# Rank-stage rework: odd pair masks on ScalarE, earlier weight folding, split input loads, scratch moved, and new release conditions for the main pass

A Trainium2 kernel in raw Bass, reviewed for correctness before it was run.

## The reference

~~~python
import numpy as np
import jax
import jax.numpy as jnp
def _softmax(x, axis=-1):
    return jax.nn.softmax(x, axis=axis)
def _gelu(x):
    return jax.nn.gelu(x, approximate=True)
def _silu(x):
    return jax.nn.silu(x)
def _sigmoid(x):
    return jax.nn.sigmoid(x)
def _layernorm(x, axis=-1, eps=1e-05):
    m = jnp.mean(x, axis=axis, keepdims=True)
    v = jnp.var(x, axis=axis, keepdims=True)
    return (x - m) / jnp.sqrt(v + eps)
def _scatter_add(tgt, idx, src, axis=0):
    return tgt.at[idx].add(src)
def _segment_sum(src, seg, n):
    return jax.ops.segment_sum(src, seg, n)
kernel_name = 'mk_gnn_resnorm_d2_gnn_r8_81a827'
def setup_inputs(seed: int=0):
    np.random.seed(seed)
    _w = jnp.asarray
    def _rec_inputs():
        import jax
        import jax.numpy as jnp
        _gk = jax.random.key(seed)
        x = -0.000202 + 1 * jax.random.normal(jax.random.fold_in(_gk, 1), (6250, 128), jnp.float32)
        src = jax.random.randint(jax.random.fold_in(_gk, 2), (100000,), 0, 6250, jnp.int32)
        dst = jax.random.randint(jax.random.fold_in(_gk, 3), (100000,), 0, 6250, jnp.int32)
        _o = jnp.argsort(dst, stable=True)
        src = src[_o]
        dst = dst[_o]
        edge_attr_128 = -8.62073e-06 + 0.999901 * jax.random.normal(jax.random.fold_in(_gk, 12), (100000, 128), jnp.float32)
        edge_type_100 = jax.random.randint(jax.random.fold_in(_gk, 14), (100000,), 0, 100, jnp.int32)
        return (x, src, dst, edge_attr_128, edge_type_100)
    x, src, dst, edge_attr_128, edge_type_100 = _rec_inputs()
    def _L0_gnn_setup():
        import jax, jax.numpy as jnp
        import numpy as np
        N_NODES, N_EDGES = (6250, 31250)
        IN_FEAT, OUT_FEAT, NUM_RELS, NUM_HEADS = (128, 128, 100, 4)
        key = jax.random.key(seed)
        ks = jax.random.split(key, 7)
        h = jax.random.normal(ks[0], (N_NODES, OUT_FEAT), dtype=jnp.float32)
        e = jax.random.normal(ks[1], (N_EDGES, IN_FEAT), dtype=jnp.float32)
        fc_w = jax.random.normal(ks[2], (NUM_HEADS * OUT_FEAT, IN_FEAT), dtype=jnp.float32) * 0.05
        attn = jax.random.normal(ks[3], (NUM_RELS, NUM_HEADS, OUT_FEAT), dtype=jnp.float32) * 0.05
        rel = jax.random.randint(ks[4], (N_EDGES,), 0, NUM_RELS, dtype=jnp.int64)
        src = jax.random.randint(ks[5], (N_EDGES,), 0, N_NODES, dtype=jnp.int64)
        dst = jax.random.randint(ks[6], (N_EDGES,), 0, N_NODES, dtype=jnp.int64)
        return {'h': h, 'e': e, 'fc_w': fc_w, 'attn': attn, 'rel': rel, 'src': src, 'dst': dst}
    _L0_gnn_all = _L0_gnn_setup()
    _L0_gnn_in = {k: v for k, v in _L0_gnn_all.items() if k in ('fc_w', 'attn')}
    del _L0_gnn_all
    def _L1_gnn_setup():
        import jax, jax.numpy as jnp
        import numpy as np
        N_NODES = 6250
        N_EDGES = 200000
        D = 128
        NEG_SLOPE = 0.01
        key = jax.random.key(seed)
        ks = jax.random.split(key, 8)
        features = jax.random.normal(ks[0], (N_NODES, D), dtype=jnp.float32)
        edge_index = jax.random.randint(ks[1], (2, N_EDGES), 0, N_NODES, dtype=jnp.int64)
        W = jax.random.normal(ks[2], (D, D), dtype=jnp.float32) * (1.0 / np.sqrt(D))
        b = jax.random.normal(ks[3], (D,), dtype=jnp.float32) * 0.01
        a1_w = jax.random.normal(ks[4], (D,), dtype=jnp.float32) * (1.0 / np.sqrt(D))
        a1_b = jax.random.normal(ks[5], (1,), dtype=jnp.float32) * 0.01
        a2_w = jax.random.normal(ks[6], (D,), dtype=jnp.float32) * (1.0 / np.sqrt(D))
        a2_b = jax.random.normal(ks[7], (1,), dtype=jnp.float32) * 0.01
        return {'features': features, 'edge_index': edge_index, 'W': W, 'b': b, 'a1_w': a1_w, 'a1_b': a1_b, 'a2_w': a2_w, 'a2_b': a2_b}
    _L1_gnn_all = _L1_gnn_setup()
    _L1_gnn_in = {k: v for k, v in _L1_gnn_all.items() if k in ('W', 'b', 'a1_w', 'a1_b', 'a2_w', 'a2_b')}
    del _L1_gnn_all
    return {'x': x, 'src': src, 'dst': dst, 'edge_attr_128': edge_attr_128, 'edge_type_100': edge_type_100, 'L0_gnn_fc_w': _L0_gnn_in['fc_w'], 'L0_gnn_attn': _L0_gnn_in['attn'], 'L1_gnn_W': _L1_gnn_in['W'], 'L1_gnn_b': _L1_gnn_in['b'], 'L1_gnn_a1_w': _L1_gnn_in['a1_w'], 'L1_gnn_a1_b': _L1_gnn_in['a1_b'], 'L1_gnn_a2_w': _L1_gnn_in['a2_w'], 'L1_gnn_a2_b': _L1_gnn_in['a2_b']}
def reference(x, src, dst, edge_attr_128, edge_type_100, L0_gnn_fc_w, L0_gnn_attn, L1_gnn_W, L1_gnn_b, L1_gnn_a1_w, L1_gnn_a1_b, L1_gnn_a2_w, L1_gnn_a2_b):
    import jax
    import jax.numpy as jnp
    def _L0_gnn_ref(h, e, fc_w, attn, rel, src, dst):
        import jax, jax.numpy as jnp
        import numpy as np
        N_NODES, N_EDGES = (6250, 31250)
        IN_FEAT, OUT_FEAT, NUM_RELS, NUM_HEADS = (128, 128, 100, 4)
        num_heads, out_feat = (attn.shape[1], attn.shape[2])
        f = (e @ fc_w.T).reshape(-1, num_heads, out_feat)
        w = attn[rel]
        feat = jnp.sum(jax.nn.leaky_relu(w * f, negative_slope=0.2), axis=1)
        msg = h[src] + feat
        return jax.ops.segment_sum(msg, dst, num_segments=h.shape[0])
    def _L1_gnn_ref(features, edge_index, W, b, a1_w, a1_b, a2_w, a2_b):
        import jax, jax.numpy as jnp
        import numpy as np
        N_NODES = 6250
        N_EDGES = 200000
        D = 128
        NEG_SLOPE = 0.01
        n = features.shape[0]
        h = features @ W.T + b
        s1 = h @ a1_w + a1_b[0]
        s2 = h @ a2_w + a2_b[0]
        src = edge_index[0]
        dst = edge_index[1]
        e = s1[src] + s2[dst]
        e = jnp.where(e >= 0, e, NEG_SLOPE * e)
        m = jax.ops.segment_max(e, src, num_segments=n)
        ex = jnp.exp(e - m[src])
        denom = jax.ops.segment_sum(ex, src, num_segments=n)
        att = ex / denom[src]
        out = jax.ops.segment_sum(att[:, None] * h[dst], src, num_segments=n)
        return out
    edge_index = jnp.stack([src, dst])
    x = _layernorm(x + _L0_gnn_ref(x, edge_attr_128, L0_gnn_fc_w, L0_gnn_attn, edge_type_100, src, dst), axis=-1)
    x = _layernorm(x + _L1_gnn_ref(x, edge_index, L1_gnn_W, L1_gnn_b, L1_gnn_a1_w, L1_gnn_a1_b, L1_gnn_a2_w, L1_gnn_a2_b), axis=-1)
    return x
_drawn_inputs = setup_inputs
def setup_inputs(seed=0):
    import zlib
    import numpy as np
    out = dict(_drawn_inputs(seed))
    spreads = {}
    factors = {'L1_gnn_b': 5.977}
    for name, (base, spread) in spreads.items():
        noise = np.random.default_rng([zlib.crc32(name.encode()), seed]).standard_normal(out[name].shape)
        drawn = base * np.exp(spread * noise) if base else spread * noise
        out[name] = jnp.asarray(drawn.astype(out[name].dtype))
    for name, factor in factors.items():
        out[name] = (out[name] * factor).astype(out[name].dtype)
    return out
~~~

## The kernel before

This version passed the check below.

Parts that the change does not touch are left out, as marked.

~~~python
from contextlib import ExitStack
import concourse.bass as bass
from concourse import mybir
ALU = mybir.AluOpType
ACT = mybir.ActivationFunctionType
AX = mybir.AxisListType
F32 = mybir.dt.float32
BF16 = mybir.dt.bfloat16
I32 = mybir.dt.int32
U16 = mybir.dt.uint16
F16 = mybir.dt.float16
P = 128
N = 6250
E = 100000
NP = P * -(-N // P)
BN = 122
BMUL, BSHIFT = 2149, 18
NS = -(-N // BN)
NX = NS * BN
NLAST = N - (NS - 1) * BN
PMAIN = 112
CHUNKS = [(q, min(q + 8, NS)) for q in range(0, NS, 8)]
EARLY = 32
RUNS = [(0, EARLY)] + [c for c in CHUNKS if c[0] >= EARLY]
BY_DVE = [q for q in range(NS) if (q % 4 == 3 if q < EARLY else q % 2 == 1)]
BY_ACT = [q for q in range(NS) if q not in BY_DVE]
HC = 4
HCHUNKS = NS // HC
TG = 4
GE = TG * P
G0 = 4 * -(-E // (4 * GE))
EP = G0 * GE
T0 = G0 * TG
HALF = T0 // 2
# ... lines 35 to 37 left out
W = 64
NREL, NH = 100, 4
D4 = NH * P
SLOTS = 4
S1 = 8
LAG = 5
AHEAD = 5
D1 = 4
HROW = P + 2
HX = P + 3
OROW = P + 1
BIG = 1.0e30
SLOPE0, SLOPE1, EPS = 0.2, 0.01, 1e-5
J = 32
PARTS3 = 3
RSLOTS = 4
RLAG = 3
CH = -(-T1 // P)
TS = CH * P * P
TRASH = 2 * TS
MAX_PASSES = max(-(-NP // W), GE // J)
PASS_IN = 16 * TG * G0 // SLOTS
PASS_SC = 16 * G0 // SLOTS
PAIR_BITS = 10
def build(nc, x, x_t, e, src_pg, dst_pg, dst_g, rel_g, fcT, attn, WT, Wn, b, a1, a1b, a2, a2b, out):
    with ExitStack() as ctx:
        def sb(name, shape, dt=F32):
            return ctx.enter_context(nc.sbuf_tensor(name, shape, dt))
        def sem(name):
            return ctx.enter_context(nc.semaphore(name))
        def sems(name, n):
            return [sem(f"{name}{i}") for i in range(n)]
        base_dram = nc.dram_tensor("base_dram", (2, G0), I32).ap()
        table = nc.dram_tensor("sorted_edges", (TRASH + NS * J, 1), F32).ap()
        h_dram = nc.dram_tensor("h_rows", (NX, HROW), F32).ap()
        loc_dram = nc.dram_tensor("sorted_sources", (TS // GE, GE), BF16).ap()
# ... lines 74 to 76 left out
        iota_col = sb("iota_col", [P, 1])
        neg_col = sb("neg_col", [P, 1])
        ident = sb("ident", [P, P])
        ident_b = sb("ident_b", [P, P], BF16)
        tri = sb("tri", [P, P])
        tri_b = sb("tri_b", [P, P], BF16)
        tri_high = sb("tri_high", [P, P], BF16)
        pair_col = sb("pair_col", [P, NS // 2], BF16)
        odd_b = sb("odd_b", [P, T0], BF16)
        sel = sb("sel", [P, 2 * NS - 1], BF16)
        ones = sb("ones", [P, P])
        neg_big = sb("neg_big", [P, 1])
        eps_col = sb("eps_col", [P, 1])
        fc_sb = sb("fc_sb", [P, D4])
        at_p = sb("at_p", [NREL, 3, D4], BF16)
        w_out = sb("w_out", [P, P])
        wt_sb = sb("wt_sb", [P, HX])
        b_rep = sb("b_rep", [P, HX])
        a_rep = sb("a_rep", [P, 2, P])
        a_col = sb("a_col", [P, 2])
# ... lines 97 to 202 left out
        both = z_flat[:, 0:CH * P].bitcast(I32)
        msg_flat = msg[:, :, :, :].rearrange("p s u k -> p (s u k)")
        blk_f, live = [msg_flat[:, j * G1:(j + 1) * G1] for j in range(2)]
        ge = msg_flat[0:NS, 2 * G1:3 * G1]
        s1_parts = msg_flat[:, TG * HROW:TG * HROW + 2 * G1].bitcast(BF16)[:, 0:G1 * PARTS3].rearrange(
            "p (g c) -> p g c", c=PARTS3)
        before = accT[0:NS, 2 * GE:2 * GE + T0]
        before_v = before.rearrange("b (g u) -> b g u", u=TG)
        cum_v = cum.rearrange("b (g u) -> b g u", u=TG)
        bk_b = e_sb[:, 0, :, :].rearrange("p u k -> p (u k)").bitcast(BF16)[:, 0:T0]
        off = e_sb[:, 1, :, :].rearrange("p u k -> p (u k)").bitcast(F16)[:, 0:T0]
        pair_b = z[:, 1, :, :].rearrange("p a k -> p (a k)").bitcast(BF16)[:, 0:T0]
        in_pair = [y_high.bitcast(BF16)[:, j * T0:(j + 1) * T0] for j in range(2)]
        low_f, high_f = z_flat[:, 0:T0], y_high[:, 0:T0]
        low_i, high_i, pair_i = low_f.bitcast(I32), high_f.bitcast(I32), y_flat[:, 0:T0].bitcast(I32)
        one_row = xg[0:NS, :, :, :].rearrange("p s u k -> p (s u k)")[:, 0:T0]
        FP = [ctx.enter_context(nc.psum_tensor(f"FP{i}", [P, 2, 512], F32)) for i in range(2)]
        WP = [ctx.enter_context(nc.psum_tensor(f"WP{i}", [P, 512], F32)) for i in range(2)]
        def turned(q):
            return FP[q // HC % 2][0:BN, 0, q % HC * P:(q % HC + 1) * P]
        def h_raw(q):
            bank = (FP[q // HC % 2][0:BN, 1, :], WP[q // HC % 2][0:BN, :])[q % HC // 2]
            return bank[:, q % 2 * HX:(q % 2 + 1) * HX]
        EPS_T = ctx.enter_context(nc.psum_tensor("EP", [P, 512], F32))
        AP_ = ctx.enter_context(nc.psum_tensor("AP", [P, 512], F32))
        def rows_of(k):
            return FP[k % 2][:, 0, :]
        def back_of(k):
            return (EPS_T[:, 0:2 * TG * PARTS3], FP[0][:, 1, 0:2 * TG * PARTS3])[k % 2]
        def sums_of(k):
            return (AP_[:, 0:OROW], FP[1][:, 1, 0:OROW])[k % 2]
        s_load = sem("s_load")
        xt_in = sem("xt_in")
        acc_free = sem("acc_free")
        acc_zero = sem("acc_zero")
        s_wcen = sem("s_wcen")
        s_wcc = sem("s_wcc")
        o_zero = sem("o_zero")
        s_iota = sem("s_iota")
        dve_step = sem("dve_step")
        s_const = sem("s_const")
        s_basew = sem("s_basew")
# ... lines 245 to 254 left out
        s_blk = sem("s_blk")
        s_rank = sem("s_rank")
        s_wa = sem("s_wa")
        s_wac = sem("s_wac")
        n_rs = sem("n_rs")
        fin_act = sem("fin_act")
        fin_dve = sem("fin_dve")
        s_picked = sem("s_picked")
        s_member = sem("s_member")
        s_pk = sem("s_pk")
        e_in = sems("e_in", SLOTS)
        rel_in = sems("rel_in", 2)
        xg_in = sems("xg_in", SLOTS)
        sc_in = sems("sc_in", SLOTS)
        s_long = sem("s_long")
        s_longd = sem("s_longd")
        s_bconst = sem("s_bconst")
        boh_ready = sem("boh_ready")
        joh_ready = sem("joh_ready")
# ... lines 274 to 344 left out
        pr_ready = sem("pr_ready")
        sm_read = sem("sm_read")
        spots_ready = sem("spots_ready")
        h_scaled = sem("h_scaled")
        step_done = sem("step_done")
        st_ready = sem("st_ready")
        n_avg = sem("n_avg")
        n_stat = sem("n_stat")
        s_out = sem("s_out")
        NLOADS = 14
        def pass_count(eng):
            eng.wait_ge(s_passes, 1)
            return eng.value_load(passes[0:1, 0:1], min_val=1, max_val=MAX_PASSES)
        def group_count(eng):
            eng.wait_ge(s_count, 1)
            return eng.value_load(more_groups[0:1, 0:1], min_val=0, max_val=G1 - G1_LEAST)
        def meet(eng, p):
            eng.sem_inc(pass_end, 1)
            eng.wait_ge(pass_go, p + 1)
            eng.sem_inc(meet_turn, 1)
        block = ctx.enter_context(nc.Block())
        @block.sync
        def _(sp):
            sp.dma_start(src_i[:, :], src_pg).then_inc(s_load, 16)
            sp.dma_start(dst_win[:, :, :], dst_g.rearrange("(p j k) -> p j k", j=2, k=GE)).then_inc(s_load, 16)
            sp.dma_start(dst_i[:, :], dst_pg).then_inc(s_load, 16)
            sp.dma_start(fc_sb[:, :], fcT).then_inc(s_load, 16)
            sp.dma_start(at_f[:, :], attn).then_inc(s_load, 16)
            sp.dma_start(wt_sb[:, 0:P], WT).then_inc(s_load, 16)
            sp.dma_start(w_out[:, :], Wn).then_inc(s_load, 16)
            for rep, row in ((b_rep[:, 0:P], b), (a_rep[:, 0, :], a2), (a_rep[:, 1, :], a1)):
                sp.dma_start(rep, row.rearrange("(o k) -> o k", o=1).to_broadcast([P, P])).then_inc(s_load, 16)
            for j, (col, bias) in enumerate(((a2, a2b), (a1, a1b))):
                sp.dma_start(a_col[:, j:j + 1], col.rearrange("(k o) -> k o", o=1)).then_inc(s_load, 16)
                sp.dma_start(ab_rep[:, j:j + 1],
                             bias.rearrange("(o k) -> o k", o=1).to_broadcast([P, 1])).then_inc(s_load, 16)
            sp.wait_ge(s_basef, 1)
            sp.dma_start(base_dram.rearrange("c (p j) -> p c j", j=2), bas_f[:, :, :]).then_inc(s_basew, 16)
            sp.wait_ge(s_basew, 16)
            sp.dma_start(win_rep[:, :, :].rearrange("p c g -> p (c g)"),
                         base_dram.rearrange("(o c) g -> o (c g)", o=1).to_broadcast([P, 2 * G0])
                         ).then_inc(s_baser, 16)
            sp.wait_ge(s_fillm, 1)
            sp.dma_start(table[0:TRASH, :].rearrange("(c p r) k -> p c (r k)", p=P, r=D4),
                         zero.rearrange("p (o r) -> p o r", o=1).to_broadcast([P, TRASH // (P * D4), D4])
                         ).then_inc(s_filled, 16)
            sp.wait_ge(acc_free, 1)
            sp.dma_start(accT[:, 0:N], x_t).then_inc(xt_in, 16)
            sp.wait_ge(s_pk, 1)
            def group(g, k, lead):
                if not lead:
                    sp.wait_ge(f_done, 2 * (g - SLOTS + 1))
                sp.dma_start(e_sb[:, k % SLOTS, :, :],
                             e[bass.ds(g * P, P), :].rearrange("p (u k) -> p u k", u=TG)).then_inc(e_in[k % SLOTS], 16)
                if k >= 2 or not lead:
                    sp.wait_ge(rel_absd, g - 1)
                sp.dma_start(rel_sb[:, k % 2, :],
                             rel_g[bass.ds(g, 1), :].to_broadcast([NREL, GE])).then_inc(rel_in[k % 2], 16)
            with sp.Fori(0, pass_count(sp)) as p:
                for k in range(SLOTS):
# ... lines 405 to 418 left out
            def sources(g, k, lead):
                if not lead:
                    sp.wait_ge(mT_ready, g - RSLOTS + 1)
                sp.dma_start(loc_row[:, k % RSLOTS, :],
                             loc_dram[bass.ds(g, 1), :].to_broadcast([P, GE])).then_inc(loc_in[k % RSLOTS], 16)
            for c in range(HCHUNKS):
                sp.wait_ge(n_hb, HC * (c + 1))
# ... lines 426 to 509 left out
                full = min(q1, NS - 1)
                pool.wait_ge(fin_act, sum(q < q1 for q in BY_ACT))
                pool.wait_ge(fin_dve, sum(q < q1 for q in BY_DVE))
                pool.dma_start(out[q0 * BN:full * BN, :].rearrange("(b p) k -> p b k", p=BN)[PMAIN:BN, :, :],
                               xn[PMAIN:BN, q0:full, :]).then_inc(out_small, 16)
            pool.wait_ge(out_small, 16 * len(CHUNKS))
        @block.scalar
        def _(act):
            act.wait_ge(s_const, 2)
            act.wait_ge(s_pk, 1)
            def numbers(g, k, lead):
                if not lead:
                    act.wait_ge(xg_in[k], PASS_IN * p + 16 * TG + (g - k - SLOTS) * 16)
                nc.scalar.activation(pks[:, k, :], pk[:, bass.ds(g, 1), :].rearrange("p o k -> p (o k)"),
                                     ACT.Copy).then_inc(pk_ready, 1)
            def relation(g, k, lead):
                act.wait_ge(rel_in[k % 2], 16 + (g - k % 2) * 8)
                if not (lead and k == 0):
                    act.wait_ge(rel_ready, g)
                nc.scalar.activation(rel_abs[:, :], rel_sb[:, k % 2, :], ACT.Abs,
                                     bias=neg_col[0:NREL, :]).then_inc(rel_absd, 1)
                act.wait_ge(rel_absd, g + 1)
                if k >= 2 or not lead:
                    act.wait_ge(w_done, TG * (g - 1))
                nc.scalar.activation(rel_oh[:, k % 2, :], rel_abs[:, :], ACT.Relu, bias=1.0,
                                     scale=-1.0).then_inc(rel_ready, 1)
            def copy(g, k, lead, u):
                act.wait_ge(w_done, TG * g + u + 1)
                if u % 2 == 0 and not (lead and 2 * k + u // 2 < 2):
                    act.wait_ge(z_done, 2 * g + u // 2 - 1)
                nc.scalar.activation(w_sb[:, u // 2, u % 2, :], WP[u % 2][:, :], ACT.Copy).then_inc(w_copied, 1)
            def blocks(g, k, lead):
                if k >= 2 or not lead:
# ... lines 543 to 580 left out
            for c in range(HCHUNKS + 1):
                if c:
                    act.wait_ge(m_rs, c)
                    for q in range(HC * (c - 1), HC * c):
                        nc.scalar.activation(xn[:, q, :], turned(q), ACT.Identity, bias=nmr[:, q:q + 1],
                                             scale=rstd[:, q:q + 1]).then_inc(n_x1, 1)
                if c < HCHUNKS:
                    run = slice(HC * c, HC * (c + 1))
                    act.wait_ge(m_var, c + 1)
                    nc.scalar.activation(rstd[:, run], mv[:, run, 1], ACT.Sqrt, bias=eps_col[0:BN, :]).then_inc(m_std, 1)
                if c == HCHUNKS // 2:
                    act.wait_ge(t_turned, 1)
# ... lines 593 to 604 left out
            def penalty(g, k, lead):
# ... lines 606 to 608 left out
                nc.scalar.activation(pen[:, k % SLOTS, :], mT[:, k % SLOTS, :], ACT.Identity, bias=neg_big[:, :],
                                     scale=BIG).then_inc(pen_ready, 1)
            def decays(g, k, lead):
                act.wait_ge(m_ready, g + 1)
                if k >= SLOTS or not lead:
                    act.wait_ge(st_ready, g - 3)
                nc.scalar.activation(decay[:, k % SLOTS:k % SLOTS + 1], dm[:, k % SLOTS:k % SLOTS + 1], ACT.Exp).then_inc(decay_ready, 1)
            def probs(g, k, lead):
                act.wait_ge(ed_ready, g + 1)
                if k >= 2 or not lead:
                    act.wait_ge(h_scaled, TG * (g - 1))
                nc.scalar.activation(pr[:, k % 2, :], ed[:, k % 2, :], ACT.Exp).then_inc(pr_ready, 1)
            def scale(g, k, lead):
                act.wait_ge(pr_ready, g + 1)
                for u in range(TG):
                    nc.scalar.activation(hg[k][:, u, 0:P + 1], hg[k][:, u, 0:P + 1], ACT.Identity, bias=0.0,
                                         scale=pr[:, k % 2, u:u + 1]).then_inc(h_scaled, 1)
            def step1(g, k, lead, ahead=True):
                if ahead:
# ... lines 628 to 664 left out
            for c, (q0, q1) in enumerate(RUNS):
                run = slice(q0, q1)
                act.wait_ge(n_var, c + 1)
                nc.scalar.activation(rstd[:, run], mv[:, run, 1], ACT.Sqrt, bias=eps_col[0:BN, :]).then_inc(n_std, 1)
                act.wait_ge(n_rs, c + 1)
                for q in [q for q in BY_ACT if q0 <= q < q1]:
                    nc.scalar.activation(xn[:, q, :], xn[:, q, :], ACT.Identity, bias=nmr[:, q:q + 1],
                                         scale=rstd[:, q:q + 1]).then_inc(fin_act, 1)
        @block.tensor
        def _(pe):
# ... lines 675 to 678 left out
                                   onehot[:, q, hf * HALF:(hf + 1) * HALF], start=(q == 0), stop=(q == NS - 1))
            mm.then_inc(s_cnt, 1)
            pe.wait_ge(s_pad, 1)
            pe.matmul(EPS_T[0:NS, 0:1], tri[0:NS, 0:NS], pad_f[:, :], start=True, stop=True).then_inc(s_bb, 1)
            pe.wait_ge(s_long, 1)
            pe.matmul(AP_[:, 0:NS], ones[0:NS, :], long_diag[:, :], start=True, stop=True).then_inc(s_longd, 1)
            pe.wait_ge(s_ge, 1)
            pe.wait_ge(s_passes, 1)
            pe.matmul(AP_[:, 0:G1], ones[0:NS, :], ge[:, :], start=True, stop=True).then_inc(s_bb, 1)
            pe.wait_ge(s_tb, 1)
            for m in range(NS // 2):
                if m >= 2:
                    pe.wait_ge(s_picked, m - 1)
                for hf in range(2):
                    part = slice(hf * HALF, (hf + 1) * HALF)
                    pe.matmul(FP[m % 2][:, hf, 0:HALF], tri_b[:, :], onehot[:, 2 * m, part], start=True, stop=False)
                    pe.matmul(FP[m % 2][:, hf, 0:HALF], tri_high[:, :], onehot[:, 2 * m + 1, part], start=False,
                              stop=False)
                    mm = pe.matmul(FP[m % 2][:, hf, 0:HALF], pair_col[:, m:m + 1].to_broadcast([P, P]), off[:, part],
                                   start=False, stop=True)
                mm.then_inc(s_rank, 1)
            pe.matmul(WP[0][:, 0:2], w_out[:, :], a_col[:, :], start=True, stop=True).then_inc(s_wa, 1)
            pe.wait_ge(s_wac, 1)
            pe.matmul(WP[1][:, 0:HX], cen[:, :], wt_sb[:, :], start=True, stop=True).then_inc(s_wcen, 1)
            pe.wait_ge(s_wcc, 1)
            pe.wait_ge(s_const, 2)
            def products(g, k, lead, u):
                pair = 2 * g + u // 2
                if u == 0:
                    pe.wait_ge(e_in[k], 16 + (g - k) * 4)
                if u % 2 == 0 and not (lead and 2 * k + u // 2 < 2):
                    pe.wait_ge(z_done, pair - 1)
                mm = pe.matmul(FP[u // 2][:, u % 2, :], e_sb[:, k, u, :], fc_sb[:, :],
                               start=True, stop=True)
                if u % 2 == 1:
# ... lines 714 to 777 left out
            pe.wait_ge(t_cast, 1)
            pe.transpose(EPS_T[0:NS, 0:BN], h_sb[:, :, HX - 1], ident[0:BN, 0:BN]).then_inc(n_s1t, 1)
            pe.wait_ge(n_s1c, 1)
            pe.matmul(AP_[:, 0:G1], s1t[:, :], bg[:, :], start=True, stop=True).then_inc(n_s1g, 1)
# ... lines 782 to 831 left out
        def _(dve):
# ... lines 833 to 854 left out
            link(v.tensor_scalar(blk_odd[:, :], iota_ci[0:NS, :], 1, None, ALU.bitwise_and))
            v.tensor_scalar(side[:, :], blk_odd[:, :], float(TS), None, ALU.mult)
            v.tensor_scalar(ident[:, :], iota_row[:, :], iota_col[:, 0:1], None, ALU.is_equal)
            v.tensor_scalar(cen[:, :], iota_row[:, :], iota_col[:, 0:1], None, ALU.is_equal)
            v.tensor_scalar(ident_b[:, :], iota_row[:, :], iota_col[:, 0:1], None, ALU.is_equal)
            v.tensor_scalar(tri[:, :], iota_row[:, :], iota_col[:, 0:1], None, ALU.is_gt)
            link(v.tensor_scalar(tri_b[:, :], iota_row[:, :], iota_col[:, 0:1], None, ALU.is_gt))
            v.tensor_scalar(cen[:, :], cen[:, :], 1.0 / P, None, ALU.subtract)
            cols = ident_b[:, 0:NS].rearrange("p (m c) -> p m c", c=2)
            v.tensor_scalar(tri_high[:, :], tri_b[:, :], float(1 << PAIR_BITS), None, ALU.mult)
            v.scalar_tensor_tensor(pair_col[:, :], cols[:, :, 1], float(1 << PAIR_BITS), cols[:, :, 0], ALU.mult,
                                   ALU.add)
            dve.wait_ge(s_load, 16 * NLOADS)
            v.tensor_reduce(bas_f[:, 1, :], dst_win[:, :, :], AX.X, ALU.max)
            link(v.tensor_reduce(bas_f[:, 0, :], dst_win[:, :, :], AX.X, ALU.min))
            v.tensor_tensor(bas_f[:, 1, :], bas_f[:, 1, :], bas_f[:, 0, :], ALU.subtract).then_inc(s_basef, 1)
            link(v.tensor_scalar(bk_i[:, :], src_i[:, :], BMUL, None, ALU.mult))
            link(v.tensor_scalar(bk_i[:, :], bk_i[:, :], BSHIFT, None, ALU.arith_shift_right))
            link(v.tensor_copy(bk_b[:, :], bk_i[:, :]))
            for q in range(NS):
                v.tensor_scalar(onehot[:, q, :], bk_b[:, :], float(q), None, ALU.is_equal).then_inc(s_oh, 1)
            link(v.tensor_copy(at_p[:, 0, :], at_f[:, :]))
            link(v.tensor_tensor(at_r[:, :], at_f[:, :], at_p[:, 0, :], ALU.subtract))
            link(v.tensor_copy(at_p[:, 1, :], at_r[:, :]))
            link(v.tensor_tensor(at_f[:, :], at_r[:, :], at_p[:, 1, :], ALU.subtract))
            v.tensor_copy(at_p[:, 2, :], at_f[:, :]).then_inc(s_const, 1)
            dve.wait_ge(s_const, 2)
            link(v.memset(pos[1], 0.0))
            link(v.tensor_scalar(pos_i[:, :], bk_i[:, :], 1, None, ALU.bitwise_and))
            link(v.tensor_copy(odd_b[:, :], pos_i[:, :]))
            link(v.tensor_scalar(pos_i[:, :], bk_i[:, :], 1, None, ALU.arith_shift_right))
            v.tensor_copy(pair_b, pos_i[:, :])
            v.tensor_scalar(pk[:, :, :].rearrange("p g u -> p (g u)"), src_i[:, :], N - 1, None, ALU.min)
            v.scalar_tensor_tensor(t_b[:, :], bk_i[:, :], float(BN), src_i[:, :], ALU.mult, ALU.subtract)
            link(v.tensor_scalar(t_a[:, :], dst_i[:, :], 256, P - 1, ALU.mult, ALU.add))
            v.tensor_tensor(pay[:, :], t_a[:, :], t_b[:, :], ALU.add)
            dve.wait_ge(s_baser, 16)
            v.tensor_tensor(dloc[:, :].rearrange("p (g u) -> p g u", u=TG),
                            dst_i[:, :].rearrange("p (g u) -> p g u", u=TG),
                            base_rep.rearrange("p (g o) -> p g o", o=1).to_broadcast([P, G0, TG]), ALU.subtract)
            link(v.tensor_reduce(passes[:, :], span_rep, AX.X, ALU.max))
            link(v.tensor_scalar(passes[:, :], passes[:, :], W, None, ALU.add))
# ... lines 897 to 905 left out
            v.tensor_tensor(off[0:NS, :].rearrange("b (g u) -> b g u", u=TG), before_v,
                            before_v[:, :, 0:1].to_broadcast([NS, G0, TG]), ALU.subtract).then_inc(s_tb, 1)
            link(v.tensor_tensor(left[:, :], cum_v[:, :, TG - 1], before_v[:, :, 0], ALU.subtract))
            link(v.tensor_reduce(longest[:, :], left[:, :], AX.X, ALU.max))
# ... lines 910 to 918 left out
            link(v.tensor_tensor(passes[:, :], passes[:, :], run_passes[:, :], ALU.max))
            v.tensor_scalar(shift[:, :], passes[:, :], float(J), float(J), ALU.mult, ALU.subtract).then_inc(s_passes, 1)
            dve.wait_ge(s_passes, 1)
            link(v.scalar_tensor_tensor(first[:, :], first[:, :], shift[0:NS, 0:1], trash[:, :], ALU.add, ALU.subtract))
            v.tensor_scalar(spot[:, :], before_v[:, :, 0], first[:, 0:1], None, ALU.add)
            link(v.tensor_scalar(left[:, :], left[:, :], shift[0:NS, 0:1], None, ALU.subtract))
            link(v.scalar_tensor_tensor(spot_m[:, :], left[:, :], 0.0, spot[:, :], ALU.is_gt, ALU.mult))
            dve.sem_inc(acc_free, 1)
            v.memset(accT[:, N:], 0.0).then_inc(acc_zero, 1)
            v.tensor_scalar(spot_i[:, :], spot_m[:, :], trash[:, 0:1], None, ALU.add)
            link(v.tensor_scalar(ge[:, :], iota_i[0:NS, 0:G1], float(GE), None, ALU.mult))
            v.tensor_scalar(ge[:, :], ge[:, :], end_f[:, 0:1], None, ALU.is_ge).then_inc(s_ge, 1)
            dve.wait_ge(s_bb, 2)
            link(v.tensor_copy(blk_f[:, :], AP_[:, 0:G1]))
            v.tensor_scalar(bg[:, :], blk_f[0:NS, :], iota_col[0:NS, 0:1], None, ALU.is_equal)
            link(v.memset(start_b[:, 0:1], 1.0))
            link(v.tensor_tensor(start_b[:, 1:G1], blk_f[:, 1:G1], blk_f[:, 0:G1 - 1], ALU.not_equal))
            v.tensor_scalar(start_b[:, :], start_b[:, :], -2.0 * BIG, BIG, ALU.mult, ALU.add)
            v.tensor_scalar(blk_i[:, :], blk_f[:, :], float(OROW), None, ALU.mult).then_inc(s_blk, 1)
            link(v.tensor_scalar(live[:, :], blk_f[:, :], float(NS), None, ALU.is_lt))
            link(v.tensor_reduce(n_live[:, :], live[:, :], AX.X, ALU.add))
            link(v.tensor_scalar(more_groups[:, :], n_live[:, :], float(S1 - 1), None, ALU.add))
            link(v.tensor_scalar(more_groups[:, :], more_groups[:, :], S1.bit_length() - 1, S1.bit_length() - 1,
                                 ALU.arith_shift_right, ALU.logical_shift_left))
            v.tensor_scalar(more_groups[:, :], more_groups[:, :], G1_LEAST, None, ALU.subtract).then_inc(s_count, 1)
            def members_of(m):
                if m >= 2:
                    dve.wait_ge(s_picked, m - 1)
                v.tensor_scalar(in_pair[m % 2], pair_b, float(m), None, ALU.is_equal).then_inc(s_member, 1)
            members_of(0)
            for m in range(NS // 2):
                if m + 1 < NS // 2:
                    members_of(m + 1)
                dve.wait_ge(s_member, m + 1)
                dve.wait_ge(s_rank, m + 1)
                v.copy_predicated(pos[m % 2].rearrange("p (a c) -> p a c", a=2),
                                  in_pair[m % 2].bitcast(U16).rearrange("p (a c) -> p a c", a=2),
                                  FP[m % 2][:, :, 0:HALF]).then_inc(s_picked, 1)
            dve.wait_ge(s_picked, NS // 2)
            link(v.tensor_tensor(pair_i, pos[0], pos[1], ALU.add))
            v.tensor_scalar(high_i, pair_i, PAIR_BITS, None, ALU.arith_shift_right)
            link(v.tensor_scalar(low_i, pair_i, (1 << PAIR_BITS) - 1, None, ALU.bitwise_and))
            link(v.copy_predicated(low_f, odd_b[:, :].bitcast(U16), high_f))
            v.tensor_scalar(rank[:, :], low_i, shift[:, 0:1], None, ALU.subtract)
            dve.wait_ge(s_wa, 1)
            v.memset(wt_sb[:, P:P + 1], 0.0)
            v.memset(b_rep[:, P:P + 1], 1.0)
            v.tensor_copy(wt_sb[:, P + 1:HX], WP[0][:, 0:2]).then_inc(s_wac, 1)
            for j in range(2):
                link(v.tensor_tensor_reduce(dot[:, :], b_rep[:, 0:P], a_rep[:, j, :], 1.0, 0.0, ALU.mult, ALU.add,
                                            dm[:, j:j + 1]))
            link(v.tensor_tensor(b_rep[:, P + 1:HX], dm[:, 0:2], ab_rep[:, :], ALU.add))
            dve.wait_ge(s_wcen, 1)
            link(v.tensor_copy(wt_sb[:, :], WP[1][:, 0:HX]))
            dve.sem_inc(s_wcc, 1)
            dve.wait_ge(s_filled, 16)
            dve.wait_ge(acc_zero, 1)
            dve.wait_ge(xt_in, 16)
            dve.sem_inc(s_pk, 1)
            def window(g, k, lead):
                if k >= 2 or not lead:
                    dve.wait_ge(agg_done, g - 1)
                v.tensor_tensor(doh[:, k % 2, :, :],
                                iota_row[:, 0:W].rearrange("p (o w) -> p o w", o=1).to_broadcast([P, TG, W]),
                                dloc[:, bass.ds(g * TG, TG)].rearrange("p (u o) -> p u o", o=1)
                                .to_broadcast([P, TG, W]), ALU.is_equal).then_inc(doh_ready, 1)
            def records(g, k, lead):
                if not (lead and k < 2):
                    dve.wait_ge(r_done, g - 1)
                v.tensor_tensor(joh[:, k % 2, :, :], iota_row[:, 0:J].rearrange("p (o w) -> p o w", o=1)
                                .to_broadcast([P, TG, J]),
                                rank[:, bass.ds(g * TG, TG)].rearrange("p (u o) -> p u o", o=1)
                                .to_broadcast([P, TG, J]), ALU.is_equal).then_inc(joh_ready, 1)
            def accumulate(g, k, lead):
                r = dve.value_load(base_rep[0:1, bass.ds(g, 1)], min_val=0, max_val=NP)
# ... lines 994 to 1004 left out
            def slope(g, k, lead):
# ... lines 1006 to 1008 left out
                v.scalar_tensor_tensor(y[:, :, :, :], z[:, :, :, :], SLOPE0, z[:, :, :, :], ALU.mult,
                                       ALU.max).then_inc(y_done, 1)
            def halve(g, k, lead):
                dve.wait_ge(y_done, g + 1)
# ... lines 1013 to 1043 left out
            with dve.Fori(0, pass_count(dve)) as p:
# ... lines 1045 to 1051 left out
                accumulate(G0 - 2, SLOTS - 2, False)
                v.tensor_scalar(dloc[:, :], dloc[:, :], float(W), None, ALU.subtract).then_inc(win_step, 1)
                dve.wait_ge(joh_ready, G0)
                v.tensor_scalar(rank[:, :], rank[:, :], float(J), None, ALU.add).then_inc(win_step, 1)
                dve.wait_ge(r_copied, 2 * G0)
                v.tensor_scalar(spot[:, :], spot[:, :], float(J), None, ALU.subtract).then_inc(win_step, 1)
                v.tensor_scalar(left[:, :], left[:, :], float(J), None, ALU.add).then_inc(win_step, 1)
                dve.wait_ge(win_step, 7 * p + 4)
                v.scalar_tensor_tensor(spot_m[:, :], left[:, :], 0.0, spot[:, :], ALU.is_gt,
# ... lines 1061 to 1064 left out
                dve.wait_ge(acc_done, G0)
                v.tensor_scalar(base_rep, base_rep, W, NP, ALU.add, ALU.min).then_inc(win_step, 1)
                dve.wait_ge(win_step, 7 * p + 7)
                meet(dve, p)
# ... lines 1069 to 1133 left out
            def members(g, k, lead):
                dve.wait_ge(loc_in[k % RSLOTS], 16 + (g - k % RSLOTS) * (16 // RSLOTS))
                v.tensor_tensor(mT[:, k % SLOTS, :], loc_row[:, k % RSLOTS, :], WP[1][:, 0:1].to_broadcast([P, GE]),
                                ALU.is_equal).then_inc(mT_ready, 1)
            def update(g, k, lead):
                r = dve.value_load(blk_i[0:1, bass.ds(g, 1)], min_val=0, max_val=NS * OROW)
# ... lines 1140 to 1154 left out
            def edge_lrelu(g, k, lead):
                dve.wait_ge(edge_summed, g + 1)
                v.scalar_tensor_tensor(el[:, 1, :], el[:, 0, :], SLOPE1, el[:, 0, :], ALU.mult,
                                       ALU.max).then_inc(edge_sloped, 1)
            def edge_shift(g, k, lead):
                dve.wait_ge(edge_sloped, g + 1)
                if k >= 2 or not lead:
                    dve.wait_ge(pr_ready, g - 1)
                v.tensor_tensor(ed[:, k % 2, :], el[:, 1, :], sm[:, :, 1], ALU.subtract).then_inc(ed_ready, 1)
            def maximum(g, k, lead):
                dve.wait_ge(pen_ready, g + 1)
                dve.wait_ge(step_done, g if not lead or k else 1)
                dve.sem_inc(dve_turn, 1)
                v.tensor_tensor_reduce(junk[:, :], pen[:, k % SLOTS, :], rows_of(k), 1.0, -BIG, ALU.add, ALU.max,
                                       vmax[:, :]).then_inc(v_done, 1)
            def max_old(g, k, lead):
                if k >= 1 or not lead:
                    dve.wait_ge(m_ready, g)
                v.tensor_tensor(top_old[:, :], top[:, :], start_b[:, bass.ds(g, 1)].to_broadcast([P, 2]),
                                ALU.min).then_inc(old_ready, 1)
            def max_raw(g, k, lead):
                dve.wait_ge(v_done, g + 1)
                dve.wait_ge(old_ready, g + 1)
                v.scalar_tensor_tensor(top[:, 0:1], vmax[:, :], s1g[:, bass.ds(g, 1)], top_old[:, 0:1], ALU.add,
                                       ALU.max).then_inc(raw_ready, 1)
            def part(at, j):
                return mparts[:, bass.ds(at, 1), 1, j:j + 1].rearrange("p o a -> p (o a)")
            def max_lrelu(g, k, lead, at):
                dve.wait_ge(raw_ready, g + 1)
                v.scalar_tensor_tensor(top[:, 1:2], top[:, 0:1], SLOPE1, top[:, 0:1], ALU.mult, ALU.max)
                v.scalar_tensor_tensor(part(at, 0), top[:, 0:1], SLOPE1, top[:, 0:1], ALU.mult,
                                       ALU.max).then_inc(top_ready, 1)
            def max_rest(g, k, lead, at):
                dve.wait_ge(top_ready, g + 1)
# ... lines 1189 to 1191 left out
                v.tensor_tensor(part(at, 1), top[:, 1:2], part(at, 0), ALU.subtract)
                v.tensor_tensor(dm[:, k % SLOTS:k % SLOTS + 1], top_old[:, 1:2], top[:, 1:2], ALU.subtract).then_inc(rest_ready, 1)
            def max_out(g, k, lead, at):
                dve.wait_ge(rest_ready, g + 1)
                v.tensor_tensor(part(at, 2), rest[:, :], part(at, 1), ALU.subtract).then_inc(m_ready, 1)
            dve.wait_ge(s_ssf, 1)
            def spread(g, k, lead):
                v.tensor_tensor(spots[k % 4], WP[0][:, 0:P].rearrange("p (o w) -> p o w", o=1).to_broadcast([P, TG, P]),
                                ssf[:, bass.ds(g * TG, TG)].rearrange("p (u o) -> p u o", o=1)
                                .to_broadcast([P, TG, P]), ALU.is_equal).then_inc(spots_ready, 1)
            def step1(g, k, lead, at, edge_at, ahead=True):
                prev = None if lead and k < 2 else (g - 2, (k - 2) % S1, lead)
# ... lines 1204 to 1223 left out
            dve.wait_ge(o_zero, 1)
            dve.wait_ge(s_blk, 1)
            def weights(q0, q1):
                link(v.tensor_scalar(rstd[:, q0:q1], o_sb[:, q0:q1, P], 1.0e-30, None, ALU.max))
# ... lines 1228 to 1296 left out
def kernel(x, src, dst, edge_attr_128, edge_type_100, L0_gnn_fc_w, L0_gnn_attn, L1_gnn_W, L1_gnn_b, L1_gnn_a1_w,
# ... lines 1298 to 1326 left out
    args = [nc.dram_tensor(k, a.shape, mybir.dt.from_np(a.dtype), kind="ExternalInput").ap()
            for k, a in arrays.items()]
    args.append(nc.dram_tensor("out_x2", (N, P), F32, kind="ExternalOutput").ap())
# ... lines 1330 to 1333 left out
~~~

## The change

The change shortens the setup stage that ranks edges within their source blocks. The masks of odd pairs are built on ScalarE as Relu(1 - |pair - m|), while VectorE builds the even ones, with four mask buffers in rotation. The small weight products move ahead of the rank loop, and the source and window loads get their own semaphores so that VectorE can start sooner. The single `s_pk` gate is removed so that edge loads and other pass work begin while ranking is still running, and the scratch `bk_b` and `off` leave `e_sb` for that purpose.

~~~diff
--- before.py
+++ after.py
@@ -82,8 +82,9 @@
         tri_b = sb("tri_b", [P, P], BF16)
         tri_high = sb("tri_high", [P, P], BF16)
         pair_col = sb("pair_col", [P, NS // 2], BF16)
         odd_b = sb("odd_b", [P, T0], BF16)
+        neg_row = sb("neg_row", [P, NS // 2])
         sel = sb("sel", [P, 2 * NS - 1], BF16)
         ones = sb("ones", [P, P])
         neg_big = sb("neg_big", [P, 1])
         eps_col = sb("eps_col", [P, 1])
@@ -208,14 +209,16 @@
             "p (g c) -> p g c", c=PARTS3)
         before = accT[0:NS, 2 * GE:2 * GE + T0]
         before_v = before.rearrange("b (g u) -> b g u", u=TG)
         cum_v = cum.rearrange("b (g u) -> b g u", u=TG)
-        bk_b = e_sb[:, 0, :, :].rearrange("p u k -> p (u k)").bitcast(BF16)[:, 0:T0]
-        off = e_sb[:, 1, :, :].rearrange("p u k -> p (u k)").bitcast(F16)[:, 0:T0]
+        bk_b = boh[:, :, :, :].rearrange("p s u k -> p (s u k)").bitcast(BF16)[:, 0:T0]
+        off = doh[:, :, :, :].rearrange("p s u k -> p (s u k)").bitcast(F16)[:, 0:T0]
         pair_b = z[:, 1, :, :].rearrange("p a k -> p (a k)").bitcast(BF16)[:, 0:T0]
         in_pair = [y_high.bitcast(BF16)[:, j * T0:(j + 1) * T0] for j in range(2)]
+        in_pair += [e_sb[:, 2 + j, :, :].rearrange("p u k -> p (u k)").bitcast(BF16)[:, 0:T0] for j in range(2)]
         low_f, high_f = z_flat[:, 0:T0], y_high[:, 0:T0]
         low_i, high_i, pair_i = low_f.bitcast(I32), high_f.bitcast(I32), y_flat[:, 0:T0].bitcast(I32)
+        pair_gap = msg[:, 1, :, :].rearrange("p u k -> p (u k)").bitcast(BF16)[:, 0:T0]
         one_row = xg[0:NS, :, :, :].rearrange("p s u k -> p (s u k)")[:, 0:T0]
         FP = [ctx.enter_context(nc.psum_tensor(f"FP{i}", [P, 2, 512], F32)) for i in range(2)]
         WP = [ctx.enter_context(nc.psum_tensor(f"WP{i}", [P, 512], F32)) for i in range(2)]
         def turned(q):
@@ -231,8 +234,10 @@
             return (EPS_T[:, 0:2 * TG * PARTS3], FP[0][:, 1, 0:2 * TG * PARTS3])[k % 2]
         def sums_of(k):
             return (AP_[:, 0:OROW], FP[1][:, 1, 0:OROW])[k % 2]
         s_load = sem("s_load")
+        s_src = sem("s_src")
+        s_win = sem("s_win")
         xt_in = sem("xt_in")
         acc_free = sem("acc_free")
         acc_zero = sem("acc_zero")
         s_wcen = sem("s_wcen")
@@ -260,9 +265,11 @@
         fin_act = sem("fin_act")
         fin_dve = sem("fin_dve")
         s_picked = sem("s_picked")
         s_member = sem("s_member")
-        s_pk = sem("s_pk")
+        s_pairs = sem("s_pairs")
+        s_gap = sem("s_gap")
+        s_member_act = sem("s_member_act")
         e_in = sems("e_in", SLOTS)
         rel_in = sems("rel_in", 2)
         xg_in = sems("xg_in", SLOTS)
         sc_in = sems("sc_in", SLOTS)
@@ -350,9 +357,9 @@
         st_ready = sem("st_ready")
         n_avg = sem("n_avg")
         n_stat = sem("n_stat")
         s_out = sem("s_out")
-        NLOADS = 14
+        NLOADS = 12
         def pass_count(eng):
             eng.wait_ge(s_passes, 1)
             return eng.value_load(passes[0:1, 0:1], min_val=1, max_val=MAX_PASSES)
         def group_count(eng):
@@ -364,10 +371,10 @@
             eng.sem_inc(meet_turn, 1)
         block = ctx.enter_context(nc.Block())
         @block.sync
         def _(sp):
-            sp.dma_start(src_i[:, :], src_pg).then_inc(s_load, 16)
-            sp.dma_start(dst_win[:, :, :], dst_g.rearrange("(p j k) -> p j k", j=2, k=GE)).then_inc(s_load, 16)
+            sp.dma_start(src_i[:, :], src_pg).then_inc(s_src, 16)
+            sp.dma_start(dst_win[:, :, :], dst_g.rearrange("(p j k) -> p j k", j=2, k=GE)).then_inc(s_win, 16)
             sp.dma_start(dst_i[:, :], dst_pg).then_inc(s_load, 16)
             sp.dma_start(fc_sb[:, :], fcT).then_inc(s_load, 16)
             sp.dma_start(at_f[:, :], attn).then_inc(s_load, 16)
             sp.dma_start(wt_sb[:, 0:P], WT).then_inc(s_load, 16)
@@ -389,9 +396,8 @@
                          zero.rearrange("p (o r) -> p o r", o=1).to_broadcast([P, TRASH // (P * D4), D4])
                          ).then_inc(s_filled, 16)
             sp.wait_ge(acc_free, 1)
             sp.dma_start(accT[:, 0:N], x_t).then_inc(xt_in, 16)
-            sp.wait_ge(s_pk, 1)
             def group(g, k, lead):
                 if not lead:
                     sp.wait_ge(f_done, 2 * (g - SLOTS + 1))
                 sp.dma_start(e_sb[:, k % SLOTS, :, :],
@@ -515,9 +521,19 @@
             pool.wait_ge(out_small, 16 * len(CHUNKS))
         @block.scalar
         def _(act):
             act.wait_ge(s_const, 2)
-            act.wait_ge(s_pk, 1)
+            act.wait_ge(s_pairs, 1)
+            act.wait_ge(s_blk, 1)
+            for m in range(1, NS // 2, 2):
+                if m >= 3:
+                    act.wait_ge(s_member_act, m // 2)
+                nc.scalar.activation(pair_gap, pair_b, ACT.Abs, bias=neg_row[:, m:m + 1]).then_inc(s_gap, 1)
+                act.wait_ge(s_gap, m // 2 + 1)
+                if m >= 5:
+                    act.wait_ge(s_picked, m - 3)
+                nc.scalar.activation(in_pair[2 + m // 2 % 2], pair_gap, ACT.Relu, bias=1.0,
+                                     scale=-1.0).then_inc(s_member_act, 1)
             def numbers(g, k, lead):
                 if not lead:
                     act.wait_ge(xg_in[k], PASS_IN * p + 16 * TG + (g - k - SLOTS) * 16)
                 nc.scalar.activation(pks[:, k, :], pk[:, bass.ds(g, 1), :].rearrange("p o k -> p (o k)"),
@@ -684,8 +700,12 @@
             pe.matmul(AP_[:, 0:NS], ones[0:NS, :], long_diag[:, :], start=True, stop=True).then_inc(s_longd, 1)
             pe.wait_ge(s_ge, 1)
             pe.wait_ge(s_passes, 1)
             pe.matmul(AP_[:, 0:G1], ones[0:NS, :], ge[:, :], start=True, stop=True).then_inc(s_bb, 1)
+            pe.matmul(WP[0][:, 0:2], w_out[:, :], a_col[:, :], start=True, stop=True).then_inc(s_wa, 1)
+            pe.wait_ge(s_wac, 1)
+            pe.matmul(WP[1][:, 0:HX], cen[:, :], wt_sb[:, :], start=True, stop=True).then_inc(s_wcen, 1)
+            pe.wait_ge(s_wcc, 1)
             pe.wait_ge(s_tb, 1)
             for m in range(NS // 2):
                 if m >= 2:
                     pe.wait_ge(s_picked, m - 1)
@@ -696,12 +716,9 @@
                               stop=False)
                     mm = pe.matmul(FP[m % 2][:, hf, 0:HALF], pair_col[:, m:m + 1].to_broadcast([P, P]), off[:, part],
                                    start=False, stop=True)
                 mm.then_inc(s_rank, 1)
-            pe.matmul(WP[0][:, 0:2], w_out[:, :], a_col[:, :], start=True, stop=True).then_inc(s_wa, 1)
-            pe.wait_ge(s_wac, 1)
-            pe.matmul(WP[1][:, 0:HX], cen[:, :], wt_sb[:, :], start=True, stop=True).then_inc(s_wcen, 1)
-            pe.wait_ge(s_wcc, 1)
+            pe.wait_ge(s_picked, NS // 2)
             pe.wait_ge(s_const, 2)
             def products(g, k, lead, u):
                 pair = 2 * g + u // 2
                 if u == 0:
@@ -860,20 +877,24 @@
             v.tensor_scalar(tri[:, :], iota_row[:, :], iota_col[:, 0:1], None, ALU.is_gt)
             link(v.tensor_scalar(tri_b[:, :], iota_row[:, :], iota_col[:, 0:1], None, ALU.is_gt))
             v.tensor_scalar(cen[:, :], cen[:, :], 1.0 / P, None, ALU.subtract)
             cols = ident_b[:, 0:NS].rearrange("p (m c) -> p m c", c=2)
+            v.tensor_scalar(neg_row[:, :], iota_row[:, 0:NS // 2], -1.0, None, ALU.mult)
             v.tensor_scalar(tri_high[:, :], tri_b[:, :], float(1 << PAIR_BITS), None, ALU.mult)
             v.scalar_tensor_tensor(pair_col[:, :], cols[:, :, 1], float(1 << PAIR_BITS), cols[:, :, 0], ALU.mult,
                                    ALU.add)
-            dve.wait_ge(s_load, 16 * NLOADS)
-            v.tensor_reduce(bas_f[:, 1, :], dst_win[:, :, :], AX.X, ALU.max)
-            link(v.tensor_reduce(bas_f[:, 0, :], dst_win[:, :, :], AX.X, ALU.min))
-            v.tensor_tensor(bas_f[:, 1, :], bas_f[:, 1, :], bas_f[:, 0, :], ALU.subtract).then_inc(s_basef, 1)
+            dve.wait_ge(s_src, 16)
             link(v.tensor_scalar(bk_i[:, :], src_i[:, :], BMUL, None, ALU.mult))
             link(v.tensor_scalar(bk_i[:, :], bk_i[:, :], BSHIFT, None, ALU.arith_shift_right))
             link(v.tensor_copy(bk_b[:, :], bk_i[:, :]))
             for q in range(NS):
                 v.tensor_scalar(onehot[:, q, :], bk_b[:, :], float(q), None, ALU.is_equal).then_inc(s_oh, 1)
+                if q == NS // 2:
+                    dve.wait_ge(s_win, 16)
+                    v.tensor_reduce(bas_f[:, 1, :], dst_win[:, :, :], AX.X, ALU.max)
+                    link(v.tensor_reduce(bas_f[:, 0, :], dst_win[:, :, :], AX.X, ALU.min))
+                    v.tensor_tensor(bas_f[:, 1, :], bas_f[:, 1, :], bas_f[:, 0, :], ALU.subtract).then_inc(s_basef, 1)
+            dve.wait_ge(s_load, 16 * NLOADS)
             link(v.tensor_copy(at_p[:, 0, :], at_f[:, :]))
             link(v.tensor_tensor(at_r[:, :], at_f[:, :], at_p[:, 0, :], ALU.subtract))
             link(v.tensor_copy(at_p[:, 1, :], at_r[:, :]))
             link(v.tensor_tensor(at_f[:, :], at_r[:, :], at_p[:, 1, :], ALU.subtract))
@@ -882,9 +903,9 @@
             link(v.memset(pos[1], 0.0))
             link(v.tensor_scalar(pos_i[:, :], bk_i[:, :], 1, None, ALU.bitwise_and))
             link(v.tensor_copy(odd_b[:, :], pos_i[:, :]))
             link(v.tensor_scalar(pos_i[:, :], bk_i[:, :], 1, None, ALU.arith_shift_right))
-            v.tensor_copy(pair_b, pos_i[:, :])
+            v.tensor_copy(pair_b, pos_i[:, :]).then_inc(s_pairs, 1)
             v.tensor_scalar(pk[:, :, :].rearrange("p g u -> p (g u)"), src_i[:, :], N - 1, None, ALU.min)
             v.scalar_tensor_tensor(t_b[:, :], bk_i[:, :], float(BN), src_i[:, :], ALU.mult, ALU.subtract)
             link(v.tensor_scalar(t_a[:, :], dst_i[:, :], 256, P - 1, ALU.mult, ALU.add))
             v.tensor_tensor(pay[:, :], t_a[:, :], t_b[:, :], ALU.add)
@@ -927,8 +948,19 @@
             v.memset(accT[:, N:], 0.0).then_inc(acc_zero, 1)
             v.tensor_scalar(spot_i[:, :], spot_m[:, :], trash[:, 0:1], None, ALU.add)
             link(v.tensor_scalar(ge[:, :], iota_i[0:NS, 0:G1], float(GE), None, ALU.mult))
             v.tensor_scalar(ge[:, :], ge[:, :], end_f[:, 0:1], None, ALU.is_ge).then_inc(s_ge, 1)
+            dve.wait_ge(s_wa, 1)
+            v.memset(wt_sb[:, P:P + 1], 0.0)
+            v.memset(b_rep[:, P:P + 1], 1.0)
+            v.tensor_copy(wt_sb[:, P + 1:HX], WP[0][:, 0:2]).then_inc(s_wac, 1)
+            for j in range(2):
+                link(v.tensor_tensor_reduce(dot[:, :], b_rep[:, 0:P], a_rep[:, j, :], 1.0, 0.0, ALU.mult, ALU.add,
+                                            dm[:, j:j + 1]))
+            link(v.tensor_tensor(b_rep[:, P + 1:HX], dm[:, 0:2], ab_rep[:, :], ALU.add))
+            dve.wait_ge(s_wcen, 1)
+            link(v.tensor_copy(wt_sb[:, :], WP[1][:, 0:HX]))
+            dve.sem_inc(s_wcc, 1)
             dve.wait_ge(s_bb, 2)
             link(v.tensor_copy(blk_f[:, :], AP_[:, 0:G1]))
             v.tensor_scalar(bg[:, :], blk_f[0:NS, :], iota_col[0:NS, 0:1], None, ALU.is_equal)
             link(v.memset(start_b[:, 0:1], 1.0))
@@ -941,41 +973,34 @@
             link(v.tensor_scalar(more_groups[:, :], more_groups[:, :], S1.bit_length() - 1, S1.bit_length() - 1,
                                  ALU.arith_shift_right, ALU.logical_shift_left))
             v.tensor_scalar(more_groups[:, :], more_groups[:, :], G1_LEAST, None, ALU.subtract).then_inc(s_count, 1)
             def members_of(m):
+                if m >= 4:
+                    dve.wait_ge(s_picked, m - 3)
+                v.tensor_scalar(in_pair[m // 2 % 2], pair_b, float(m), None, ALU.is_equal).then_inc(s_member, 1)
+            members_of(0)
+            for m in range(NS // 2):
+                if m % 2 == 0:
+                    dve.wait_ge(s_member, m // 2 + 1)
+                else:
+                    dve.wait_ge(s_member_act, m // 2 + 1)
+                dve.wait_ge(s_rank, m + 1)
                 if m >= 2:
                     dve.wait_ge(s_picked, m - 1)
-                v.tensor_scalar(in_pair[m % 2], pair_b, float(m), None, ALU.is_equal).then_inc(s_member, 1)
-            members_of(0)
-            for m in range(NS // 2):
-                if m + 1 < NS // 2:
-                    members_of(m + 1)
-                dve.wait_ge(s_member, m + 1)
-                dve.wait_ge(s_rank, m + 1)
                 v.copy_predicated(pos[m % 2].rearrange("p (a c) -> p a c", a=2),
-                                  in_pair[m % 2].bitcast(U16).rearrange("p (a c) -> p a c", a=2),
+                                  in_pair[m % 2 * 2 + m // 2 % 2].bitcast(U16).rearrange("p (a c) -> p a c", a=2),
                                   FP[m % 2][:, :, 0:HALF]).then_inc(s_picked, 1)
+                if m % 2 == 0 and m + 2 < NS // 2:
+                    members_of(m + 2)
             dve.wait_ge(s_picked, NS // 2)
             link(v.tensor_tensor(pair_i, pos[0], pos[1], ALU.add))
             v.tensor_scalar(high_i, pair_i, PAIR_BITS, None, ALU.arith_shift_right)
             link(v.tensor_scalar(low_i, pair_i, (1 << PAIR_BITS) - 1, None, ALU.bitwise_and))
             link(v.copy_predicated(low_f, odd_b[:, :].bitcast(U16), high_f))
-            v.tensor_scalar(rank[:, :], low_i, shift[:, 0:1], None, ALU.subtract)
-            dve.wait_ge(s_wa, 1)
-            v.memset(wt_sb[:, P:P + 1], 0.0)
-            v.memset(b_rep[:, P:P + 1], 1.0)
-            v.tensor_copy(wt_sb[:, P + 1:HX], WP[0][:, 0:2]).then_inc(s_wac, 1)
-            for j in range(2):
-                link(v.tensor_tensor_reduce(dot[:, :], b_rep[:, 0:P], a_rep[:, j, :], 1.0, 0.0, ALU.mult, ALU.add,
-                                            dm[:, j:j + 1]))
-            link(v.tensor_tensor(b_rep[:, P + 1:HX], dm[:, 0:2], ab_rep[:, :], ALU.add))
-            dve.wait_ge(s_wcen, 1)
-            link(v.tensor_copy(wt_sb[:, :], WP[1][:, 0:HX]))
-            dve.sem_inc(s_wcc, 1)
+            link(v.tensor_scalar(rank[:, :], low_i, shift[:, 0:1], None, ALU.subtract))
             dve.wait_ge(s_filled, 16)
             dve.wait_ge(acc_zero, 1)
             dve.wait_ge(xt_in, 16)
-            dve.sem_inc(s_pk, 1)
             def window(g, k, lead):
                 if k >= 2 or not lead:
                     dve.wait_ge(agg_done, g - 1)
                 v.tensor_tensor(doh[:, k % 2, :, :],
~~~

## The check

The check is the build for the chip, then a run in the instruction-level simulator with its race detector on. The run must end, and the outputs must be finite and agree with the reference within bounds. The ways it can end:

A. it passes
B. a data race: two accesses to the same memory (SBUF, PSUM or DRAM) that nothing orders, a PSUM bank conflict among them
C. a semaphore race: a wait that different increments can meet, or an increment or clear that is not ordered with a wait and can change what the wait sees
D. deadlock or hang: instructions wait on each other for ever, whether the build finds the cycle, the simulator stops, or the run times out
E. NaN or inf turns up in an output or on the way
F. wrong values: finite, but they differ from the reference by more than the check allows
G. a read of memory that was never written or still holds another tile's data, or an access out of bounds
H. the build refuses the kernel: no space, an operand or instruction that the hardware rules do not allow, or a check of the builder such as low-precision accumulation
I. the chip stops the program with an error

## The review, before the run

Sizes: NS = 52, so the pair loop has 26 trips. G0 = 196, T0 = 784, HALF = 392 and SLOTS = 4.

**`e_sb` slots 2 and 3 (least trusted).** The new masks `in_pair[2]` and `in_pair[3]` are the first 784 bf16 elements of `e_sb[:, 2]` and `e_sb[:, 3]`. That is 392 of the 512 fp32 words in each slot. ScalarE writes them with `nc.scalar.activation(in_pair[2 + m // 2 % 2], ...)`, and VectorE reads them in `copy_predicated` for every odd m.

SyncE also writes these slots, in `group`: `sp.dma_start(e_sb[:, k % SLOTS, :, :], ...)`. Before the change, `sp.wait_ge(s_pk, 1)` held that queue until VectorE had finished ranking. That wait is deleted and nothing replaces it.

SyncE's remaining gates are `acc_free` and the `s_passes` wait inside `pass_count`. VectorE raises both before the pair loop starts.

In the lead trips `f_done` is skipped. The `rel_absd` wait stands after the `e_sb` load, so within its own group it guards only `rel_sb`. Groups 0, 1 and 2 therefore issue their `e_sb` loads with no further wait.

The slot 2 load has no order against ScalarE's mask writes for m = 1, 5, ..., 25 or against VectorE's reads of them. The load can overwrite a mask, or a mask can overwrite edge features that PE later multiplies.

Slot 3 is held only by `rel_absd >= 1` from group 2. ScalarE raises that after its mask loop, whose last trip has waited only for `s_picked >= 22`. VectorE's read of `in_pair[3]` at m = 23 is still unordered.

PE's new `pe.wait_ge(s_picked, NS // 2)` does not hold SyncE. Lines 405 to 418 are not shown, but a guard there would have been redundant with the old `s_pk`.

**Mask rotation itself.** Even masks alternate buffers 0 and 1, odd masks 2 and 3. Reuse comes four pairs later and waits `s_picked >= m - 3`, which is exactly copy m - 4 finished. `s_gap` and `s_member_act` each get 13 increments and the waits go up to 13. `pair_gap` is rewritten only after the previous Relu (`s_member_act >= m // 2`). Safe.

**`pos` and FP banks.** VectorE and PE both wait `s_picked >= m - 1` before reusing parity m % 2. `s_rank` orders the matmuls before the copy. Safe.

**`pair_gap` in `msg`.** It may overlap `ge`. ScalarE waits `s_blk`, which follows VectorE's `s_bb >= 2`, so PE has already read `ge`. `blk_f` and `live` lie below it if G1 is about 248. Safe on the visible lines.

**`bk_b` in `boh`, `off` in `doh`.** `bk_b` is dead after the one-hot loop. `off` is last read by the matmul behind `s_rank` 26, which VectorE awaits before `window` writes `doh`. The shapes of `boh` and `doh` are not shown. They need 784 two-byte elements, which fits if they are fp32.

**Weight products.** The chain s_ge, s_bb, s_wa, s_wac, s_wcen, s_wcc has no cycle: PE issues the second `s_bb` product before `s_wa`, and VectorE waits `s_bb` after `s_wcc`. Where `dot` lives is not shown.

**Loads.** With source and window moved out, 5 + 3 + 4 = 12 loads remain on `s_load`, matching `NLOADS = 12`.

**`pk` for ScalarE.** It is written after `s_pairs` but well before `s_blk`, with linked VectorE steps between. Safe.

**Numerics.** Pair numbers are small integers, exact in bf16. Relu gives exactly 1 or 0, so the U16 predicate is sound.

The unordered DMA could also produce wrong values or NaN, but the race detector should report the overlap first.

Chances: A 6%, B 84%, C 1%, D 2%, E 1%, F 2%, G 2%, H 2%, I 0%.

Forecast: B.

## The result

The version failed with a data race.

~~~text
RaceCondition: Single-core race (core 0)
WRITE(room) without proper synchronization with prior op WRITE(room) that updates e_in2 to 16, but this WRITE only waited on e_in2 >= 0. The prior op is SDMA packets on HWDGE queue of SP (qSPDynamicHW) engines 0,1,2,3,4,5,6,7,8,9,10,11,12,13,14,15 (#22 on engine 0).
Prior Instruction I-93 :  SP DMACopy out=[dt.float32@room_set+3104:[[5152, 128], [1, 512]]] in=[dt.float32@in_e_set+131072:[[512, 128], [1, 512]]] queue=qSPDynamicHW mode=Copy oob_is_err=True cce_op=AluOpType.bypass single_packet=False ant_dge_precooked=True  update:S[e_in2]+=16
Current Instruction I-8766 : ACT Activation wait:S[s_gap]>=1 out=[dt.bfloat16@room_set+6208:[[10304, 128], [1, 784]]] in=[dt.bfloat16@room_set+9280:[[10304, 128], [1, 784]], 1, -1, 0] func=ActivationFunctionType.Relu  update:S[s_member_act]++1
~~~

## The repair

A later version passed the same check. Against the failing version:

~~~diff
--- before.py
+++ after.py
@@ -208,19 +208,19 @@
         s1_parts = msg_flat[:, TG * HROW:TG * HROW + 2 * G1].bitcast(BF16)[:, 0:G1 * PARTS3].rearrange(
             "p (g c) -> p g c", c=PARTS3)
         before = accT[0:NS, 2 * GE:2 * GE + T0]
         before_v = before.rearrange("b (g u) -> b g u", u=TG)
         cum_v = cum.rearrange("b (g u) -> b g u", u=TG)
         bk_b = boh[:, :, :, :].rearrange("p s u k -> p (s u k)").bitcast(BF16)[:, 0:T0]
         off = doh[:, :, :, :].rearrange("p s u k -> p (s u k)").bitcast(F16)[:, 0:T0]
         pair_b = z[:, 1, :, :].rearrange("p a k -> p (a k)").bitcast(BF16)[:, 0:T0]
         in_pair = [y_high.bitcast(BF16)[:, j * T0:(j + 1) * T0] for j in range(2)]
-        in_pair += [e_sb[:, 2 + j, :, :].rearrange("p u k -> p (u k)").bitcast(BF16)[:, 0:T0] for j in range(2)]
+        in_pair += [f.bitcast(BF16)[:, 0:T0] for f in (w_flat[:, 0:HALF], w_flat[:, HALF:T0])]
         low_f, high_f = z_flat[:, 0:T0], y_high[:, 0:T0]
         low_i, high_i, pair_i = low_f.bitcast(I32), high_f.bitcast(I32), y_flat[:, 0:T0].bitcast(I32)
         pair_gap = msg[:, 1, :, :].rearrange("p u k -> p (u k)").bitcast(BF16)[:, 0:T0]
         one_row = xg[0:NS, :, :, :].rearrange("p s u k -> p (s u k)")[:, 0:T0]
         FP = [ctx.enter_context(nc.psum_tensor(f"FP{i}", [P, 2, 512], F32)) for i in range(2)]
         WP = [ctx.enter_context(nc.psum_tensor(f"WP{i}", [P, 512], F32)) for i in range(2)]
         def turned(q):
             return FP[q // HC % 2][0:BN, 0, q % HC * P:(q % HC + 1) * P]
         def h_raw(q):
~~~

## Why

The fault is one memory range with two owners. The new line `in_pair += [e_sb[:, 2 + j, :, :]...bitcast(BF16)[:, 0:T0] for j in range(2)]` puts the odd-pair masks in slots 2 and 3 of the edge-feature ring. The same change deletes `sp.wait_ge(s_pk, 1)`, which kept SyncE from filling that ring until VectorE had finished ranking.

The tool's numbers name the slot and both trips.
- The DMA writes 512 fp32 words from word 3104 of `room`. It reads from 131072 = 2 * 128 * 512 and raises `e_in2`. That is group 2, k = 2, loading `e_sb` slot 2.
- The Activation writes 784 bf16 elements from 6208 on, which is fp32 word 3104. It covers 392 words, all inside the DMA's range.
- Its wait is `s_gap` >= 1. The code waits `m // 2 + 1` with m odd, so this is m = 1, and the output is `in_pair[2 + 0]`, again slot 2.

The order of events follows from the code. VectorE raises `s_passes` and then `acc_free`, both before its pair loop. SyncE passes `sp.wait_ge(acc_free, 1)`, loads `accT`, and enters the pass loop. In `group`, `f_done` is skipped when `lead` is true. The `rel_absd` wait comes after the `e_sb` load of its own group. So group 2's load goes out with nothing tying it to the masks.

ScalarE starts its masks after `s_pairs` and `s_blk`, and none of its waits up to the mask writes is on `e_in2`. Hence the message says "only waited on e_in2 >= 0". Waiting there would not have been enough: the mask would still replace features that PE needs. The load must come after the last read of the masks, or the masks must live elsewhere.

The repair takes the second way, with the single line that moves the masks to `w_flat[:, 0:HALF]` and `w_flat[:, HALF:T0]`. Each half is 392 fp32 words, exactly 784 bf16. No mask write or read then touches `e_sb`, so this removes the conflict itself and does not merely quiet the check.

The definition of `w_flat` is left out. If it views `w_sb`, its next writer on the lines shown is ScalarE's `copy`. That writer follows the mask loop on the same engine and waits on `w_done`. PE raises `w_done` in the main pass, after `pe.wait_ge(s_picked, NS // 2)`, so the last mask read is also covered.

Restoring `sp.wait_ge(s_pk, 1)` and the VectorE increment would be another way, at the cost of the early loads; not run.

The split load semaphores, `NLOADS`, `neg_row`, the earlier weight products and the `s_picked` waits of the mask rotation have no part in this. Moving `off` out of slot 1 was needed once the gate was gone, because the pair loop's matmuls still read it. On the lines shown `bk_b` is last read in the one-hot loop, which VectorE issues before it raises `acc_free`. The repair keeps both moves.

The message shows only the first conflict, on slot 2. The conflicts of later trips and of slot 3 follow from the code but were not reported.

## On a chip

It would most likely do harm on a chip. If the load lands first, the masks replace 392 words per partition of group 2's features while `e_in2` already stands at 16, so PE multiplies mask bits; if it lands between a mask's write and its read, `copy_predicated` takes feature bits as its predicate. This rests on the code and on the Trainium skill's page "Trainium Architecture — The Big Picture", which says that engines run in parallel and are ordered only through semaphores; no chip run is shown.

## The review in hindsight

The review named the fault and the letter. The deciding step was to ask what the deleted gate had protected: "That wait is deleted and nothing replaces it." It then traced `group` trip by trip and saw that `f_done` is skipped in the lead trips and that the `rel_absd` wait stands after the `e_sb` load. From this it concluded that "The slot 2 load has no order against ScalarE's mask writes for m = 1, 5, ..., 25". The tool reported that load against the write for m = 1.

It also checked the tempting substitute, PE's wait on `s_picked`, and rightly said that it does not hold SyncE. For the hidden lines 405 to 418 it argued that a guard there would have been redundant under the old `s_pk`, and the run bears out that none orders this load.

Its account of slot 3 follows from the visible waits, but the run stopped earlier and does not test it.

## What to carry to other kernels

When a change removes a broad gate so that work can start early, list every buffer that the freed queue writes, and search for scratch views placed in those same bytes. Check the views the change adds as well as the old ones it moves away. In the first trips of a ring the reuse waits are usually skipped, so read which wait really stands before the first write to each slot. A wait on one engine, such as PE here, does not by itself hold back a DMA issued from another queue; look for a wait in the issuing queue that depends on it.
